# A change to a kernel

A Trainium2 kernel in raw Bass. Each change is traced through the code before it is run; then its result is given, and at the end why.

## The inputs

From the reference program:

~~~python
kernel_name = 'mk_adj_preln_d4_adj_256_30c2d3'
~~~

The reference program's inputs, by name, type and shape:

~~~text
x: float32 [16, 1024, 256]
adj: float32 [16, 1024, 1024]
L0_gnn_W1: float32 [5, 256, 512]
L0_gnn_b1: float32 [5, 512]
L0_gnn_W2: float32 [5, 512, 256]
L0_gnn_b2: float32 [5, 256]
L0_gnn_fusion_w: float32 [5]
L1_gnn_weight: float32 [256, 256]
L1_gnn_bias: float32 [256]
L2_gnn_weight: float32 [512, 256]
L2_gnn_bias: float32 [256]
L3_gnn_epsilon: float32 []
L3_gnn_W1: float32 [256, 1024]
L3_gnn_b1: float32 [1024]
L3_gnn_rms_weight: float32 [1024]
L3_gnn_W2: float32 [1024, 256]
L3_gnn_b2: float32 [256]
~~~

## The kernel

This version passes the check below. Parts that the changes do not touch are left out, as marked.

~~~python
import numpy as np
import concourse.bass as bass
from concourse import mybir
from contextlib import ExitStack
GROUPS = [list(range(25)), [0, 1, 2, 3, 4, 5, 6, 7, 8], [0, 9, 10, 11, 12, 13, 14], [6, 7, 8, 12, 13, 14],
          [3, 4, 5, 9, 10, 11]]
SPACES = [(25, 4, [0]), (15, 8, [1, 2, 3, 4])]
def shape_constants():
    consts = {"identity": np.eye(128, dtype=np.float32)}
    for s, (nodes, per_tile, groups) in enumerate(SPACES):
        rows = nodes * per_tile
        pair = np.zeros((rows, len(groups), rows), np.float32)
# ... lines 13 to 21 left out
def gnn_stack(nc, t_in, out, scratch):
    f32, f32r = mybir.dt.float32, mybir.dt.float32r
    ALU, ACT, AX = mybir.AluOpType, mybir.ActivationFunctionType, mybir.AxisListType
    x_d, adj_d = t_in["x"], t_in["adj"]
    B, N, D = x_d.shape
    H = t_in["L3_gnn_W1"].shape[1]
    H0 = t_in["L0_gnn_W1"].shape[2]
    P = 128
    NT = N // P
    ND = D // P
    NH = H // P
    HALF = N // 2
    TH = NT // 2
    CH = 2 * P
    NC = N // CH
    LN_EPS, DEG_EPS, RMS_EPS = 1e-5, 1e-8, 1e-6
    F0 = SPACES[0][0]
    ctx = ExitStack()
    with ctx:
        def sb(name, shape, dt=f32, scope=ctx):
            return scope.enter_context(nc.sbuf_tensor(name, shape, dt))
        def sem(name):
            return ctx.enter_context(nc.semaphore(name))
        wa_hi, wa_lo = sb("wa_hi", [P, ND, D], f32r), sb("wa_lo", [P, ND, D], f32r)
        wb_hi, wb_lo = sb("wb_hi", [P, 2 * ND, D], f32r), sb("wb_lo", [P, 2 * ND, D], f32r)
# ... lines 47 to 54 stand in the diff
        epsilon_col = sb("epsilon_col", [P, 1])
        ps = ctx.enter_context(nc.psum_tensor("ps", [P, 8, 512], f32))
        AGG, RING, HID, DOWN = (0, 1, 2), (3, 4), (5, 6), 7
# ... lines 58 to 65 left out
        v_fw = sb("v_fw", [P, 4, NG], scope=early)
        v_red = sb("v_red", [P, 4], scope=early)
# ... lines 68 to 82 left out
        VC = max(v["rows"] * v["tiles"] for v in V)
# ... lines 84 to 89 left out
        adj_hi, adj_lo = sb("adj_hi", [P, NT, N], f32r), sb("adj_lo", [P, NT, N], f32r)
        raw = sb("raw", [P, 2, N])
        x = sb("x_rows", [P, NT, D])
        tail = sb("tail", [P, NT, D])
        h_hi, h_lo = sb("h_hi", [P, NT, D], f32r), sb("h_lo", [P, NT, D], f32r)
        y = sb("y", [P, TH, D])
        pt_hi, pt_lo = sb("pt_hi", [P, ND, HALF], f32r), sb("pt_lo", [P, ND, HALF], f32r)
        ht_hi, ht_lo = sb("ht_hi", [P, ND, HALF], f32r), sb("ht_lo", [P, ND, HALF], f32r)
        agg = sb("agg", [P, ND, N])
        ac_hi, ac_lo = sb("ac_hi", [P, ND, CH], f32r), sb("ac_lo", [P, ND, CH], f32r)
# ... lines 100 to 107 stand in the diff
        msq, rms = sb("msq", [P, 2]), sb("rms", [P, 2])
        def f(view):
            return view.bitcast(f32)
        w_in, w_hi_ok, w_ok = sem("w_in"), sem("w_hi_ok"), sem("w_ok")
        const_in, vectors_in, const_ok = sem("const_in"), sem("vectors_in"), sem("const_ok")
# ... lines 113 to 116 left out
        v_deg_pow, v_deg_safe, v_var_ok, v_rstd = sem("v_deg_pow"), sem("v_deg_safe"), sem("v_var_ok"), sem("v_rstd")
        v_ag_ok, v_tr, v_ant = sem("v_ag_ok"), sem("v_tr"), sem("v_ant")
        v_h_ok, v_y_mm, v_y_ok = sem("v_h_ok"), sem("v_y_mm"), sem("v_y_ok")
# ... lines 120 to 126 stand in the diff
        rowsum_ok = sem("rowsum_ok")
        deg_ok, inv_ok = sem("deg_ok"), sem("inv_ok")
        bn_ok, stats_ok = sem("bn_ok"), sem("stats_ok")
        ve_ok, rstd_ok = sem("ve_ok"), sem("rstd_ok")
        y_ok, h_hi_ok, h_ok = sem("y_ok"), sem("h_hi_ok"), sem("h_ok")
        hs_ok = sem("hs_ok")
        agg_mm = sem("agg_mm")
        pt_hi_ok, pt_ok = sem("pt_hi_ok"), sem("pt_ok")
        agg_ok = sem("agg_ok")
        ht_mm, ht_hi_ok = sem("ht_mm"), sem("ht_hi_ok")
# ... lines 137 to 147 stand in the diff
        waits_apart = {e.engine: sem(f"waits_apart_{n}") for n, e in (("sp", nc.sync), ("dve", nc.vector), ("pool", nc.gpsimd))}
        X_DMAS = 3
        RING_USES = 28
        PAIRS = NH // 2
        def upto(graph, per_graph, n):
            return graph * per_graph + n
        def ring_use(graph, n):
            return graph * RING_USES + 8 + n
        ring_of = {("w", 1, 0): 8, ("w", 1, 1): 10, ("ht", 2, 0): 12, ("w", 2, 0): 14, ("ht", 2, 1): 16,
# ... lines 157 to 172 stand in the diff
            for L in (1, 2, 3):
# ... lines 174 to 253 stand in the diff
            for step in prologue_steps():
                do(step, -1, None, True)
            for step, age in body_steps(False, True):
# ... lines 257 to 269 left out
        def wait_apart(engine, semaphore, value):
            engine.wait_ge(semaphore, value)
            engine.sem_inc(waits_apart[engine.engine], 1)
        def bank(n, width=512):
            return ps[:, n, 0:width]
# ... lines 275 to 278 left out
        def _(sp):
# ... lines 280 to 332 left out
            def rows(tensor, graph, lo, hi):
                if isinstance(graph, int):
                    return tensor[graph, lo:hi, :]
                return tensor[bass.ds(graph, 1), lo:hi, :].rearrange("a p n -> (a p) n")
            def do(step, i, j, first):
# ... lines 338 to 348 stand in the diff
                        graph = i + ahead
                        if isinstance(i, int) and i == -1 and tile < 1:
# ... lines 351 to 354 left out
                        elif isinstance(graph, int) and graph == B - 1:
                            pass
                        else:
# ... lines 358 to 363 stand in the diff
            run(sp, do)
            sp.wait_ge(stored, 16 * NC * B)
        @block.gpsimd
        def _(pool):
# ... lines 368 to 383 left out
                r, n = v["rows"], v["ng"] * v["tiles"]
# ... lines 385 to 391 left out
                    last = nc.gpsimd.tensor_tensor(v["deg"][:, 2, k:k + m], v["deg"][:, 1, k:k + m], minus_half[0:r, 0:m], ALU.pow)
# ... lines 393 to 395 left out
            def do(step, i, j, first):
                kind = step[0]
                pro = isinstance(i, int) and i < 0
                if kind == "rstd":
                    _, L, half = step
                    b = i + 1 if L == 1 else i
                    wait_apart(pool, stats_ok, upto(b, 3 * NT, (L - 1) * NT + (half + 1) * TH))
                    k = 2 * (L - 1) + half
                    nc.gpsimd.tensor_scalar(ve[:, :], mv[:, half * TH:(half + 1) * TH, 1], LN_EPS, None, ALU.add).then_inc(ve_ok, 1)
                    pool.wait_ge(ve_ok, upto(b, 6, k + 1))
# ... lines 406 to 440 stand in the diff
                    _, c, p = step
                    if p > 0:
                        n = upto(j, 3 * NC, 3 * c + p)
                        pool.wait_ge(sq_ok, upto(j, PAIRS * NC, PAIRS * c + p + 1))
# ... lines 445 to 453 stand in the diff
        def _(act):
            act.wait_ge(v_fw_sub, 1)
            nc.scalar.activation(v_fw[:, 1, :], v_fw[:, 0, :], ACT.Exp, bias=v_red[:, 1:2], accum_out=v_red[:, 2:3]).then_inc(v_fw_exp, 1)
# ... lines 457 to 462 left out
                r, tiles = v["rows"], v["tiles"]
# ... lines 464 to 486 left out
            def do(step, i, j, first):
# ... lines 488 to 508 left out
                elif kind == "pt":
# ... lines 510 to 512 left out
                    if L < 3:
# ... lines 514 to 517 left out
                        elif not first:
                            act.wait_ge(w_mm, upto(i, 8, 0))
                        nc.scalar.activation(pt_hi[:, d, :], bank(AGG[n % 3]), ACT.Copy).then_inc(pt_hi_ok, 1)
                    else:
# ... lines 522 to 535 stand in the diff
                    n = PAIRS * c + p
                    act.wait_ge(up_mm, upto(j, PAIRS * NC, n + 1))
                    if not (isinstance(j, int) and j == 0 and c == 0):
                        act.wait_ge(act_ok, upto(j, PAIRS * NC, n - PAIRS + p * 0 + 1))
                    src = bank(HID[p % 2]).rearrange("p (a b) -> p a b", b=CH)
                    for q in range(2):
                        k = 2 * p + q
                        last = nc.scalar.activation(hid[:, k, :], src[:, q, :], ACT.Identity, bias=b1_col[:, k:k + 1])
                    last.then_inc(hid_ok, 1)
                    if p == 0:
                        if not (isinstance(j, int) and j == 0 and c == 0):
                            act.wait_ge(col_mm, upto(j, NC, c))
                    elif p > 1:
                        act.wait_ge(sum_ok, upto(j, 3 * NC, 3 * c + p - 1))
                    dst = sq if p else sq_sum
                    for q in range(2):
# ... lines 552 to 564 stand in the diff
            vd = [0]
            def link(ins):
                vd[0] += 1
                ins.then_inc(v_dve, 1)
# ... lines 569 to 576 stand in the diff
                for t in range(v["tiles"]):
                    last = nc.vector.bn_stats(v["st"][:, t, :], v["x"][:, t, :])
                link(last)
# ... lines 580 to 585 left out
                r, tiles, ng = v["rows"], v["tiles"], v["ng"]
# ... lines 587 to 620 left out
                r, tiles = v["rows"], v["tiles"]
# ... lines 622 to 642 left out
            def do(step, i, j, first):
# ... lines 644 to 658 left out
                elif kind == "deg":
# ... lines 660 to 662 left out
                    nc.vector.tensor_scalar(deg[:, 1, :], deg[:, 0, :], DEG_EPS, None, ALU.add).then_inc(deg_ok, 1)
                    dve.wait_ge(deg_ok, upto(i, 1, 1))
                    nc.vector.reciprocal(inv_deg[:, :], deg[:, 1, :]).then_inc(inv_ok, 1)
# ... lines 666 to 676 stand in the diff
                    dve.wait_ge(h_hi_ok, upto(i, 3 * NT, n + 1))
                    nc.vector.scalar_tensor_tensor(out=h_lo[:, t, :], in0=y[:, t % TH, :], scalar=0.0, in1=f(h_hi[:, t, :]),
                                                   op0=ALU.max, op1=ALU.subtract).then_inc(h_ok, 1)
                elif kind == "pt":
                    _, L, c, d = step
                    if L < 3:
# ... lines 683 to 690 stand in the diff
                elif kind == "w":
                    _, L, c, p = step
                    u = ring_use(i, ring_of["w", L, c] + p)
                    dve.wait_ge(w_mm, upto(i, 8, 4 * (L - 1) + 2 * c + p + 1))
                    t0 = c * TH + 2 * p
# ... lines 696 to 699 left out
                    else:
# ... lines 701 to 704 left out
                        dve.wait_ge(relu_ok, upto(i, NT // 2, t0 // 2 + 1))
                        dve.wait_ge(y_ok, upto(i, 3 * NT, NT + t0 + 2))
# ... lines 707 to 728 stand in the diff
                        dve.wait_ge(agg_ok, upto(j, 4, 2 * (c // 2) + 2))
                    if c == 0 and not (isinstance(j, int) and j == 0):
# ... lines 731 to 734 left out
                    src = agg[:, :, c * CH:(c + 1) * CH]
# ... lines 736 to 738 left out
                elif kind == "sumsq":
                    c = step[1]
                    dve.wait_ge(col_mm, upto(j, NC, c + 1))
# ... lines 742 to 773 stand in the diff
                    dve.wait_ge(tail_ok, upto(j, NT, 2 * c + 2))
                    t2 = tail[:, 2 * c:2 * c + 2, :]
                    nc.vector.tensor_tensor(t2, bank(DOWN).rearrange("p (a b) -> p a b", b=D), t2, ALU.add).then_inc(res_ok, 1)
# ... lines 777 to 785 stand in the diff
            pe.wait_ge(const_in, 16 * (1 + 2 * len(V)))
            pe.wait_ge(const_ok, 2)
            done_tr, gidx, use = 0, 0, 0
            for s, v in enumerate(V):
                r, tiles = v["rows"], v["tiles"]
# ... lines 791 to 835 left out
            def ring_wait(u):
                if not (isinstance(u, int) and u < 2):
                    pe.wait_ge(ring_free, u - 1)
# ... lines 839 to 851 left out
            def do(step, i, j, first):
# ... lines 853 to 863 left out
                elif kind == "agg2":
                    _, L, m = step
                    pe.wait_ge(h_ok, upto(i, 3 * NT, (L - 1) * NT + m + 1))
# ... lines 867 to 873 stand in the diff
                        last = agg_unit(L, 0, d, m)
                        if m == NT - 1:
                            last.then_inc(agg_mm, 1)
                elif kind == "agg1":
                    _, L, d, m = step
                    if m == 0:
                        if L == 1 and d == 0:
# ... lines 881 to 898 stand in the diff
                        pe.wait_ge(pt_ok, upto(i, 8, 4 * (L - 1) + 2 * c + 2))
# ... lines 900 to 902 left out
                    for q in range(2):
                        o = bank(RING[p])[:, q * D:(q + 1) * D]
                        at = slice((2 * p + q) * P, (2 * p + q + 1) * P)
# ... lines 906 to 912 left out
                elif kind == "up":
                    _, c, p = step
                    zero = isinstance(j, int) and j == 0 and c == 0
                    if p == 0:
                        pe.wait_ge(ac_ok, upto(j, NC, c + 1))
                        if not zero:
                            pe.wait_ge(msq_ok, upto(j, NC, c))
                            if c == 0:
# ... lines 921 to 927 stand in the diff
                        k = 2 * p + q
                        o = bank(HID[p % 2])[:, q * CH:(q + 1) * CH]
                        for d in range(ND):
                            last = three(o, w1_hi[:, d, k * P:(k + 1) * P], w1_lo[:, d, k * P:(k + 1) * P], ac_hi[:, d, :], ac_lo[:, d, :],
                                         d == 0, d == ND - 1)
                    last.then_inc(up_mm, 1)
                elif kind == "sumsq":
                    c = step[1]
                    pe.wait_ge(sum_ok, upto(j, 3 * NC, 3 * (c + 1)))
                    for q in range(2):
                        for a in range(2):
                            last = nc.tensor.matmul(bank(HID[0])[:, q:q + 1], sq_sum[:, a, q * P:(q + 1) * P], ones[:, 0:1],
                                                    start=(a == 0), stop=(a == 1))
# ... lines 941 to 948 stand in the diff
                    if p == 0 and c > 0:
                        pe.wait_ge(res_ok, upto(j, NC, c))
                    pe.wait_ge(act_ok, upto(j, PAIRS * NC, n + 1))
                    for a in range(2):
                        k = 2 * p + a
                        for q in range(2):
                            at = slice(q * P, (q + 1) * P)
# ... lines 956 to 962 left out
def build(nc, arrays):
    f32 = mybir.dt.float32
    t_in = {n: nc.dram_tensor(f"in_{n}", a.shape, f32, kind="ExternalInput").ap() for n, a in arrays.items()}
    shape = arrays["x"].shape
    out = nc.dram_tensor("out_x", shape, f32, kind="ExternalOutput").ap()
    scratch = nc.dram_tensor("scratch_rows", (shape[0], SPACES[0][0], shape[2]), f32, kind="Internal").ap()
# ... lines 969 to 979 left out
~~~

## The check

Each version is built for the chip and then run in the instruction-level simulator with its race detector on. The run must end, and the outputs must be finite and agree with the reference within bounds. A version can fail by a data race, a semaphore race, a deadlock, NaN or inf, wrong values, a read of memory that it has not written, or a refusal by the build. The simulator fills memory that was never written with NaN and refuses most reads of bytes that still belong to an earlier tile.

## Change 1, to the kernel above

~~~diff
--- before.py
+++ after.py
@@ -47,8 +47,7 @@
         w1_hi, w1_lo = sb("w1_hi", [P, ND, H], f32r), sb("w1_lo", [P, ND, H], f32r)
         w2_hi, w2_lo = sb("w2_hi", [P, NH, D], f32r), sb("w2_lo", [P, NH, D], f32r)
         ident = sb("ident", [P, P])
-        eps_ident = sb("eps_ident", [P, P])
-        ones = sb("ones", [P, P])
+        ones = sb("ones", [P, 1])
         bias1, bias2, bias3 = (sb(n, [P, D]) for n in ("bias1", "bias2", "bias3"))
         b1_col, rmsw_col = sb("b1_col", [P, NH]), sb("rmsw_col", [P, NH])
         minus_half = sb("minus_half", [P, 8])
@@ -100,8 +99,9 @@
         hid = sb("hid", [P, NH, CH])
         sq_sum, sq = sb("sq_sum", [P, 2, CH]), sb("sq", [P, 2, CH])
         act_hi, act_lo = sb("act_hi", [P, 2, 2, CH], f32r), sb("act_lo", [P, 2, 2, CH], f32r)
-        rdiag = sb("rdiag", [P, CH])
-        fixed = sb("fixed", [P, P])
+        rms_rows = sb("rms_rows", [P, 2, P])
+        hs = sb("hs", [P, 2, D])
+        fixed = sb("fixed", [P, 2, P])
         st, mv = sb("st", [P, NT, 6]), sb("mv", [P, NT, 2])
         ve, rstd = sb("ve", [P, TH]), sb("rstd", [P, TH])
         deg, inv_deg = sb("deg", [P, 2, NT]), sb("inv_deg", [P, NT])
@@ -120,7 +120,7 @@
         v_hid_mm, v_hid_ok = sem("v_hid_mm"), sem("v_hid_ok")
         v_ring_mm, v_ring_free = sem("v_ring_mm"), sem("v_ring_free")
         v_acc_in, v_stored, v_done = sem("v_acc_in"), sem("v_stored"), sem("v_done")
-        x_in = sem("x_in")
+        x_in = [sem("x_in0"), sem("x_in1")]
         adj_in = [sem("adj_in0"), sem("adj_in1")]
         tr_mm, adj_hi_ok = sem("tr_mm"), sem("adj_hi_ok")
         ring_free = sem("ring_free")
@@ -137,11 +137,12 @@
         w_mm = sem("w_mm")
         relu_ok = sem("relu_ok")
         xb_ok, tail_ok = sem("xb_ok"), sem("tail_ok")
-        fix_ok = sem("fix_ok")
+        fsum_ok = sem("fsum_ok")
+        fix_hi_ok, fix_ok = sem("fix_hi_ok"), sem("fix_ok")
         ac_hi_ok, ac_ok = sem("ac_hi_ok"), sem("ac_ok")
         up_mm, hid_ok, sq_ok = sem("up_mm"), sem("hid_ok"), sem("sq_ok")
         sum_ok = sem("sum_ok")
-        col_mm, msq_ok, rms_ok, rdiag_ok, bcast_mm = (sem(n) for n in ("col_mm", "msq_ok", "rms_ok", "rdiag_ok", "bcast_mm"))
+        col_mm, msq_ok, rms_ok, rms_rows_ok, bcast_mm = (sem(n) for n in ("col_mm", "msq_ok", "rms_ok", "rms_rows_ok", "bcast_mm"))
         scaled_ok = sem("scaled_ok")
         silu_ok, act_hi_ok, act_ok, down_mm = (sem(n) for n in ("silu_ok", "act_hi_ok", "act_ok", "down_mm"))
         res_ok, stored = sem("res_ok"), sem("stored")
@@ -157,16 +158,15 @@
                    ("w", 2, 1): 18}
         def tr_use(graph, tile, g):
             return ring_use(graph, 2 * tile + g - 8)
-        COST = {"agg2": 1.3, "agg1": 0.65, "tr": 0.45, "w1": 1.3, "w2": 2.6, "ht": 0.45}
-        def mlp_steps(chunk, part):
-            up = [(0.6, ("chunk_split", chunk))] + [(1.4, ("up", chunk, p)) for p in range(PAIRS)]
-            down = [(2.6, ("sumsq", chunk)), (3.2, ("bcast", chunk)), (1.3, ("scale", chunk))]
-            for p in range(PAIRS + 2):
-                if p < PAIRS:
-                    down.append((1.0 if p else 0.6, ("act", chunk, p)))
-                if p >= 2:
-                    down.append((0.5, ("down", chunk, p - 2)))
-            down.append((0.2, ("result", chunk)))
+        COST = {"agg2": 1.3, "agg1": 0.65, "tr": 0.45, "w1": 1.3, "w2": 2.6, "ht": 0.45, "fill": 2.4}
+        def mlp_steps(c, part):
+            up = [(0.6, ("chunk_split", c))] + [(1.4, ("up", c, p)) for p in range(PAIRS)]
+            down = [(2.4, ("sumsq", c)), (0.8, ("rms", c)), (1.3, ("rms_rows", c)), (0.9, ("bcast", c)),
+                    (0.3, ("scale", c, 0)), (0.1, ("silu", c, 0)), (0.1, ("scale", c, 1)), (0.6, ("silu", c, 1)),
+                    (0.6, ("act", c, 0)), (0.1, ("scale", c, 2)), (0.6, ("silu", c, 2)), (0.6, ("act", c, 1)),
+                    (0.3, ("down", c, 0)), (0.1, ("scale", c, 3)), (0.6, ("silu", c, 3)), (0.3, ("act", c, 2)),
+                    (0.3, ("down", c, 1)), (0.6, ("act", c, 3)), (0.3, ("down", c, 2)), (0.6, ("down", c, 3)),
+                    (0.1, ("result", c))]
             return {"up": up, "down": down, "all": up + down}[part]
         def front_steps(nxt):
             o = []
@@ -174,80 +174,93 @@
                 last = L == 3
                 o += [("split", L, 0), ("split", L, 1)]
                 if L > 1:
-                    o += [("w", L - 1, 1, 0), ("w", L - 1, 1, 1)]
-                    o += [("stats", L, t) for t in range(TH, NT)] if L == 1 else []
-                    o += [("rstd", L, 1)]
+                    o += [("fill",), ("w", L - 1, 1, 0), ("split", L, 2)]
+                    o += [("fix", 0), ("fix", 1)] * last
+                    o += [("sum_fix", 2), ("sum_fix", 3)] * last
+                    o += [("w", L - 1, 1, 1), ("split", L, 3), ("rstd", L, 1)]
+                    o += [("fix", 2), ("fix", 3), ("sum_fix", 4), ("sum_fix", 5)] * last
+                    o += [("hs", 0)] * (L == 2)
+                else:
+                    o += [("split", L, 2), ("split", L, 3)]
                 for m in range(NT):
-                    if m + 2 < TH:
-                        o.append(("split", L, m + 2))
                     if L == 2 and m == 1:
-                        o += [("hs", 0), ("ht", 0)]
+                        o.append(("hs", 1))
+                    if m == 1:
+                        o += [("norm", L, t) for t in range(TH, NT)]
                     if m == 2:
-                        o += [("norm", L, t) for t in range(TH, NT)]
-                        o += [("split", L, TH)]
-                    if TH - 1 <= m < NT - 2:
-                        o.append(("split", L, m + 2))
-                    if m == NT - 2:
-                        pass
-                    if last and m % 2 == 0:
-                        o.append(("fix", m))
-                        o.append(("fix", m + 1))
+                        o += [("split", L, t) for t in (TH, TH + 1)]
+                    if m == 4:
+                        o += [("split", L, t) for t in (TH + 2, TH + 3)]
+                    if L == 2 and m == 2:
+                        o.append(("ht", 0))
+                    if L == 2 and m == 4:
+                        o.append(("ht", 1))
+                    if last and m in (4, 6):
+                        o += [("fix", m), ("fix", m + 1)] + [("sum_fix", 6), ("sum_fix", 7)] * (m == 4)
                     o.append(("agg2", L, m))
                     if L == 1:
                         o.append(("tr", 0, TH + m // 2, m % 2))
-                o.append(("pt", L, 0, 0))
-                o.append(("pt", L, 0, 1))
+                    if last and nxt and m == 3:
+                        o += [("tail", t) for t in range(TH)] + [("load_x", 0)]
+                o += [("pt", L, 0, 0), ("pt", L, 0, 1)]
                 if L == 1:
                     o += [("deg",)]
                     o += [("xb", t) for t in range(NT)]
-                if L == 2:
-                    o += [("hs", 1)]
                 if last:
-                    o += [("tail", t) for t in range(NT)] + [("load_x",)] * nxt
-                for m in range(NT):
-                    o.append(("agg1", L, 0, m))
-                    if last and nxt:
-                        o.append(("tr", 1, m // 4, (m // 2) % 2)) if m % 2 == 0 else None
-                    if not last and m == 4:
-                        o += [("w", L, 0, 0), ("w", L, 0, 1)]
-                        if L == 2:
-                            o += [("ht", 1)]
-                        o += [("rstd", L + 1, 0)] + [("norm", L + 1, t) for t in range(TH)]
-                o.append(("pt", L, 1, 0))
-                for m in range(NT):
-                    o.append(("agg1", L, 1, m))
-                    if last and nxt and m % 2 == 0:
-                        o.append(("tr", 1, 2 + m // 4, (m // 2) % 2))
-                o.append(("pt", L, 1, 1))
+                    o += [("mlp_before",)]
+                    o += [("tail", t) for t in range(0 if not nxt else TH, NT)] + [("load_x", 1)] * nxt
+                for d in range(ND):
+                    for m in range(NT):
+                        o.append(("agg1", L, d, m))
+                        if last and nxt and m % 2 == 0:
+                            o.append(("tr", 1, 2 * d + m // 4, (m // 2) % 2))
+                        if last and nxt and d == 1:
+                            o += [("stats", 1, m)] * (m < TH)
+                        if not last and d == 0 and m in (4, 5):
+                            o.append(("w", L, 0, m - 4))
+                            if m == 5:
+                                o += [("rstd", L + 1, 0)]
+                        if L == 2 and d == 0 and m >= 5:
+                            o.append({5: ("hs", 2), 6: ("ht", 2), 7: ("hs", 3)}[m])
+                        if not last and d == 0 and m == 7:
+                            o += [("norm", L + 1, t) for t in range(TH)]
+                        if L == 2 and d == 1 and m == 1:
+                            o += [("ht", 3), ("sum_fix", 0), ("sum_fix", 1)]
+                    o.append(("pt", L, 1, d))
                 if last and nxt:
-                    o += [("stats", 1, t) for t in range(NT)]
-                    o += [("rstd", 1, 0)] + [("norm", 1, t) for t in range(TH)] + [("rstd", 1, 1)]
+                    o += [("rstd", 1, 0)] + [("norm", 1, t) for t in range(TH)]
+                    o += [("stats", 1, t) for t in range(TH, NT)] + [("rstd", 1, 1)]
             return o
+        def merge(front, others, age, until=None):
+            end = next((n for n, step in enumerate(front) if step == until), len(front))
+            cost = [COST.get(step[0] if step[0] != "w" else f"w{step[1]}", 0.0) for step in front]
+            scale = sum(cost[:end]) / max(sum(g for g, _ in others), 1e-9) * 0.98
+            merged, gap, others = [], 0.0, list(others)
+            for n, step in enumerate(front):
+                if n == end:
+                    merged += [(s, age) for _, s in others]
+                    others = []
+                if step[0] not in ("fill", "mlp_before"):
+                    merged.append((step, 0))
+                gap += cost[n]
+                while others and gap >= others[0][0] * scale:
+                    gap -= others[0][0] * scale
+                    merged.append((others.pop(0)[1], age))
+            return merged + [(s, age) for _, s in others]
         def body_steps(with_tail, nxt):
-            others = []
-            if with_tail:
-                others = mlp_steps(0, "down")
-                for c in range(1, NC):
-                    others += mlp_steps(c, "all")
-            merged, gap = [], 0.0
-            for step in front_steps(nxt):
-                if step[0] == "tail" and step[1] == 0:
-                    merged += [(s, 1) for _, s in others]
-                    others = []
-                merged.append((step, 0))
-                gap += COST.get(step[0] if step[0] != "w" else f"w{step[1]}", 0.0)
-                while others and gap >= others[0][0]:
-                    gap -= others[0][0]
-                    merged.append((others.pop(0)[1], 1))
-            assert not others
-            return merged + [(s, 0) for _, s in mlp_steps(0, "up")]
+            others = mlp_steps(0, "down") if with_tail else []
+            for c in range(1, NC if with_tail else 0):
+                others += mlp_steps(c, "all")
+            front = front_steps(nxt)
+            cut = front.index(("mlp_before",))
+            return merge(front[:cut], others, 1) + merge(front[cut:], mlp_steps(0, "up"), 0)
         def epilogue_steps():
             others = mlp_steps(0, "down")
             for c in range(1, NC):
                 others += mlp_steps(c, "all")
             return [(s, 1) for _, s in others]
         def prologue_steps():
-            return [("load_x",)] + [("tr", 1, t, g) for t in range(TH) for g in range(2)] + \
+            return [("load_x", 0), ("load_x", 1)] + [("tr", 1, t, g) for t in range(TH) for g in range(2)] + \
                 [("stats", 1, t) for t in range(NT)] + \
                 [("rstd", 1, 0)] + [("norm", 1, t) for t in range(TH)] + [("rstd", 1, 1)]
         def run(engine, do):
@@ -338,11 +351,15 @@
                 kind = step[0]
                 nxt = i + 1
                 if kind == "load_x":
+                    half = step[1]
                     if not (first and isinstance(i, int) and i < 0):
-                        wait_apart(sp, tail_ok, upto(i, NT, NT))
-                    sp.dma_start(x[0:F0, 0, :], rows(scratch, nxt, 0, F0)).then_inc(x_in, 16)
-                    sp.dma_start(x[F0:P, 0, :], rows(x_d, nxt, F0, P)).then_inc(x_in, 16)
-                    sp.dma_start(x[:, 1:NT, :], rows(x_d, nxt, P, N).rearrange("(t p) d -> p t d", p=P)).then_inc(x_in, 16)
+                        wait_apart(sp, tail_ok, upto(i, NT, (half + 1) * TH))
+                    if half == 0:
+                        sp.dma_start(x[0:F0, 0, :], rows(scratch, nxt, 0, F0)).then_inc(x_in[0], 16)
+                        sp.dma_start(x[F0:P, 0, :], rows(x_d, nxt, F0, P)).then_inc(x_in[0], 16)
+                        sp.dma_start(x[:, 1:TH, :], rows(x_d, nxt, P, HALF).rearrange("(t p) d -> p t d", p=P)).then_inc(x_in[0], 16)
+                    else:
+                        sp.dma_start(x[:, TH:NT, :], rows(x_d, nxt, HALF, N).rearrange("(t p) d -> p t d", p=P)).then_inc(x_in[1], 16)
                 elif kind == "tr":
                     _, ahead, tile, g = step
                     if g == 1:
@@ -358,6 +375,9 @@
                             load_adj(graph + 1, tile + 2 - NT, False)
                 elif kind == "result":
                     c = step[1]
+                    if not (isinstance(j, int) and j == 0 and c == 0):
+                        if c > 0:
+                            wait_apart(sp, stored, upto(j, 16 * NC, 16 * c))
                     wait_apart(sp, res_ok, upto(j, NC, c + 1))
                     sp.dma_start(rows(out, j, c * CH, (c + 1) * CH).rearrange("(t p) d -> p t d", p=P),
                                  tail[:, 2 * c:2 * c + 2, :]).then_inc(stored, 16)
@@ -406,35 +426,35 @@
                     if not (pro and half == 0):
                         pool.wait_ge(y_ok, upto(b, 3 * NT, (L - 1) * NT + half * TH))
                     nc.gpsimd.tensor_tensor(rstd[:, :], ve[:, :], minus_half[:, 0:TH], ALU.pow).then_inc(rstd_ok, 1)
-                elif kind == "norm":
-                    _, L, t = step
-                    half = t // TH
-                    b = i + 1 if (L == 1 and half == 0) else i
-                    n = (L - 1) * NT + t
-                    if t % TH == 0:
-                        wait_apart(pool, rstd_ok, upto(b, 6, 2 * (L - 1) + half + 1))
-                        if L == 3 and half == 0 or L == 2 and half == 1:
-                            wait_apart(pool, ht_mm, upto(b, 4, 4 if L == 3 else 2))
-                    if not (pro and n < TH):
-                        wait_apart(pool, h_ok, upto(b, 3 * NT, n - TH + 1))
-                    nc.gpsimd.tensor_scalar(y[:, t % TH, :], x[:, t, :], mv[:, t, 0:1], rstd[:, t % TH:t % TH + 1],
-                                            ALU.subtract, ALU.mult).then_inc(y_ok, 1)
                 elif kind == "hs":
-                    half = step[1]
-                    if half == 0:
-                        pool.wait_ge(deg_ok, upto(i, 1, 1))
-                    for t in range(half * TH, (half + 1) * TH):
-                        wait_apart(pool, h_ok, upto(i, 3 * NT, NT + t + 1))
-                        nc.gpsimd.tensor_scalar(y[:, t % TH, :], y[:, t % TH, :], 0.0, deg[:, 1, t:t + 1],
+                    pair = step[1]
+                    if pair == 0:
+                        wait_apart(pool, deg_ok, upto(i, 1, 1))
+                    if pair > 0 or not first:
+                        wait_apart(pool, ht_mm, upto(i, TH, pair))
+                    wait_apart(pool, y_ok, upto(i, 3 * NT, NT + 2 * pair + 2))
+                    for t in (2 * pair, 2 * pair + 1):
+                        nc.gpsimd.tensor_scalar(hs[:, t % 2, :], y[:, t % TH, :], 0.0, deg[:, 1, t:t + 1],
                                                 ALU.max, ALU.mult).then_inc(hs_ok, 1)
+                elif kind == "sum_fix":
+                    t = step[1]
+                    n = upto(i, 3 * NT, 3 * t)
+                    if t >= 2 or not first:
+                        wait_apart(pool, fix_ok, upto(i, NT, t - 1))
+                    dh, dl = adj_hi[:, t, t * P:(t + 1) * P], adj_lo[:, t, t * P:(t + 1) * P]
+                    fx = fixed[:, t % 2, :]
+                    nc.gpsimd.tensor_scalar(fx, ident[:, :], epsilon_col[:, 0:1], None, ALU.mult).then_inc(fsum_ok, 1)
+                    for q, part in enumerate((f(dh), f(dl))):
+                        pool.wait_ge(fsum_ok, n + q + 1)
+                        nc.gpsimd.tensor_tensor(fx, fx, part, ALU.add).then_inc(fsum_ok, 1)
                 elif kind == "xb":
                     t = step[1]
                     pool.wait_ge(y_ok, upto(i, 3 * NT, t + 1))
                     nc.gpsimd.tensor_tensor(x[:, t, :], x[:, t, :], bias1[:, :], ALU.add).then_inc(xb_ok, 1)
                 elif kind == "tail":
                     t = step[1]
-                    if not first:
-                        pool.wait_ge(stored, upto(i, 16 * NC, 0))
+                    if not first and t % 2 == 0:
+                        pool.wait_ge(stored, upto(i - 1, 16 * NC, 16 * (t // 2 + 1)))
                     pool.wait_ge(y_ok, upto(i, 3 * NT, 2 * NT + t + 1))
                     nc.gpsimd.tensor_tensor(tail[:, t, :], x[:, t, :], bias3[:, :], ALU.add).then_inc(tail_ok, 1)
                 elif kind == "up":
@@ -445,9 +465,11 @@
                         if p > 1:
                             pool.wait_ge(sum_ok, n - 1)
                         nc.gpsimd.tensor_tensor(sq_sum[:, :, :], sq_sum[:, :, :], sq[:, :, :], ALU.add).then_inc(sum_ok, 1)
-                elif kind == "bcast":
+                elif kind == "rms":
                     c = step[1]
                     pool.wait_ge(msq_ok, upto(j, NC, c + 1))
+                    if c > 0:
+                        pool.wait_ge(rms_rows_ok, upto(j, NC, c))
                     nc.gpsimd.tensor_tensor(rms[:, :], msq[:, :], minus_half[:, 0:2], ALU.pow).then_inc(rms_ok, 1)
             run(pool, do)
         @block.scalar
@@ -522,14 +544,14 @@
                         if not first and c == 0 and d == 0:
                             act.wait_ge(ac_ok, upto(i, NC, 0))
                         nc.scalar.activation(agg[:, d, c * HALF:(c + 1) * HALF], bank(AGG[n % 3]), ACT.Copy).then_inc(agg_ok, 1)
-                elif kind == "ht":
-                    c = step[1]
+                elif kind == "ht" and step[1] % 2:
+                    c = step[1] // 2
+                    act.wait_ge(ht_mm, upto(i, TH, 2 * c + 2))
+                    if c == 1:
+                        act.wait_ge(w_mm, upto(i, 8, 6))
+                    elif not first:
+                        act.wait_ge(w_mm, upto(i, 8, 0))
                     for d in range(ND):
-                        act.wait_ge(ht_mm, upto(i, 4, 2 * c + d + 1))
-                        if c == 1:
-                            act.wait_ge(w_mm, upto(i, 8, 6))
-                        elif not first:
-                            act.wait_ge(w_mm, upto(i, 8, 0))
                         nc.scalar.activation(ht_hi[:, d, :], bank(RING[d]), ACT.Copy).then_inc(ht_hi_ok, 1)
                 elif kind == "up":
                     _, c, p = step
@@ -552,13 +574,26 @@
                         k = 2 * p + q
                         last = nc.scalar.activation(dst[:, q, :], src[:, q, :], ACT.Square, bias=b1_col[:, k:k + 1])
                     last.then_inc(sq_ok, 1)
-                elif kind == "act":
+                elif kind == "fix":
+                    t = step[1]
+                    act.wait_ge(fsum_ok, upto(i, 3 * NT, 3 * t + 3))
+                    if t == 0:
+                        act.wait_ge(agg_mm, upto(i, 12, 8))
+                    nc.scalar.activation(adj_hi[:, t, t * P:(t + 1) * P], fixed[:, t % 2, :], ACT.Copy).then_inc(fix_hi_ok, 1)
+                elif kind == "silu":
                     _, c, p = step
-                    act.wait_ge(scaled_ok, upto(j, 2 * NC, 2 * c + p // 2 + 1))
+                    n = PAIRS * c + p
+                    act.wait_ge(scaled_ok, upto(j, PAIRS * NC, n + 1))
                     for q in range(2):
                         k = 2 * p + q
                         last = nc.scalar.activation(hid[:, k, :], hid[:, k, :], ACT.Silu, scale=rmsw_col[:, k:k + 1])
                     last.then_inc(silu_ok, 1)
+                    act.wait_ge(silu_ok, upto(j, PAIRS * NC, n + 1))
+                    if p >= 2:
+                        act.wait_ge(down_mm, upto(j, PAIRS * NC, n - 1))
+                    elif c > 0:
+                        act.wait_ge(down_mm, upto(j, PAIRS * NC, PAIRS * c))
+                    nc.scalar.activation(act_hi[:, p % 2], hid[:, 2 * p:2 * p + 2, :], ACT.Copy).then_inc(act_hi_ok, 1)
             run(act, do)
         @block.vector
         def _(dve):
@@ -569,8 +604,8 @@
                 dve.wait_ge(v_dve, vd[0])
             dve.wait_ge(const_in, 16 * (1 + 2 * len(V)))
             dve.wait_ge(vectors_in, 16 * 9)
-            nc.vector.reduce_max(v_red[:, 0:1], v_fw[:, 0, :], axis=AX.X)
-            link(nc.vector.tensor_scalar(eps_ident[:, :], ident[:, :], epsilon_col[:, 0:1], None, ALU.mult))
+            link(nc.vector.reduce_max(v_red[:, 0:1], v_fw[:, 0, :], axis=AX.X))
+            dve.wait_ge(const_ok, 2)
             nc.vector.tensor_scalar(v_red[:, 1:2], v_red[:, 0:1], -1.0, None, ALU.mult).then_inc(v_fw_sub, 1)
             dve.wait_ge(v_x_in, 16 * B * len(V))
             for s, v in enumerate(V):
@@ -666,11 +701,28 @@
                     dve.wait_ge(inv_ok, upto(i, 1, 1))
                 elif kind == "stats":
                     _, L, t = step
-                    b = i + 1 if L == 1 else i
+                    if t % 2 == 0:
+                        b = i + 1
+                        if t == 0:
+                            dve.wait_ge(x_in[0], upto(b, 16 * X_DMAS, 16 * X_DMAS))
+                        if t == TH:
+                            dve.wait_ge(x_in[1], upto(b, 16, 16))
+                        layer_stats(b, t, t, pro)
+                elif kind == "norm":
+                    _, L, t = step
+                    half = t // TH
+                    b = i + 1 if (L == 1 and half == 0) else i
                     n = (L - 1) * NT + t
-                    if L == 1 and t == 0:
-                        dve.wait_ge(x_in, upto(b, 16 * X_DMAS, 16 * X_DMAS))
-                    layer_stats(b, n, t, pro)
+                    if t % TH == 0:
+                        dve.wait_ge(rstd_ok, upto(b, 6, 2 * (L - 1) + half + 1))
+                        if L == 2 and half == 1:
+                            dve.wait_ge(hs_ok, upto(b, NT, TH))
+                        if L == 3 and half == 0:
+                            dve.wait_ge(hs_ok, upto(b, NT, NT))
+                    if not (pro and n < TH):
+                        dve.wait_ge(h_ok, upto(b, 3 * NT, n - TH + 1))
+                    nc.vector.tensor_scalar(y[:, t % TH, :], x[:, t, :], mv[:, t, 0:1], rstd[:, t % TH:t % TH + 1],
+                                            ALU.subtract, ALU.mult).then_inc(y_ok, 1)
                 elif kind == "split":
                     _, L, t = step
                     n = (L - 1) * NT + t
@@ -683,8 +735,8 @@
                         n = agg_group(L, c, d)
                         dve.wait_ge(pt_hi_ok, upto(i, 8, n + 1))
                         nc.vector.tensor_tensor(pt_lo[:, d, :], bank(AGG[n % 3]), f(pt_hi[:, d, :]), ALU.subtract).then_inc(pt_ok, 1)
-                elif kind == "ht":
-                    c = step[1]
+                elif kind == "ht" and step[1] % 2:
+                    c = step[1] // 2
                     for d in range(ND):
                         dve.wait_ge(ht_hi_ok, upto(i, 4, 2 * c + d + 1))
                         nc.vector.tensor_tensor(ht_lo[:, d, :], bank(RING[d]), f(ht_hi[:, d, :]), ALU.subtract).then_inc(ring_free, 1)
@@ -707,22 +759,12 @@
                         nc.vector.scalar_tensor_tensor(out=x[:, t0:t0 + 2, :], in0=o, scalar=0.0, in1=x[:, t0:t0 + 2, :],
                                                        op0=ALU.max, op1=ALU.add).then_inc(ring_free, 1)
                     dve.wait_ge(ring_free, u + 1)
-                    for q in range(2):
-                        layer_stats(i, L * NT + t0 + q, t0 + q, False)
+                    layer_stats(i, L * NT + t0, t0, False)
                 elif kind == "fix":
                     t = step[1]
                     dh, dl = adj_hi[:, t, t * P:(t + 1) * P], adj_lo[:, t, t * P:(t + 1) * P]
-                    n = upto(i, 4 * NT, 4 * t)
-                    if t == 0:
-                        dve.wait_ge(agg_mm, upto(i, 12, 8))
-                    nc.vector.tensor_tensor(fixed[:, :], f(dh), f(dl), ALU.add).then_inc(fix_ok, 1)
-                    dve.wait_ge(fix_ok, n + 1)
-                    nc.vector.tensor_tensor(fixed[:, :], fixed[:, :], eps_ident[:, :], ALU.add).then_inc(fix_ok, 1)
-                    dve.wait_ge(fix_ok, n + 2)
-                    nc.vector.tensor_copy(dh, fixed[:, :]).then_inc(fix_ok, 1)
-                    dve.wait_ge(fix_ok, n + 3)
-                    nc.vector.tensor_tensor(dl, fixed[:, :], f(dh), ALU.subtract).then_inc(fix_ok, 1)
-                    dve.wait_ge(fix_ok, n + 4)
+                    dve.wait_ge(fix_hi_ok, upto(i, NT, t + 1))
+                    nc.vector.tensor_tensor(dl, fixed[:, t % 2, :], f(dh), ALU.subtract).then_inc(fix_ok, 1)
                 elif kind == "chunk_split":
                     c = step[1]
                     if c % 2 == 0:
@@ -742,32 +784,25 @@
                     if c > 0:
                         dve.wait_ge(rms_ok, upto(j, NC, c))
                     nc.vector.tensor_scalar(msq[:, :], bank(HID[0], 2), 1.0 / H, RMS_EPS, ALU.mult, ALU.add).then_inc(msq_ok, 1)
-                elif kind == "bcast":
+                elif kind == "rms_rows":
                     c = step[1]
                     dve.wait_ge(rms_ok, upto(j, NC, c + 1))
                     if c > 0:
                         dve.wait_ge(bcast_mm, upto(j, NC, c))
                     for q in range(2):
-                        last = nc.vector.tensor_scalar(rdiag[:, q * P:(q + 1) * P], ident[:, :], rms[:, q:q + 1], None, ALU.mult)
-                    last.then_inc(rdiag_ok, 1)
+                        last = nc.vector.tensor_scalar(rms_rows[:, q, :], ident[:, :], 0.0, rms[:, q:q + 1], ALU.mult, ALU.add)
+                    last.then_inc(rms_rows_ok, 1)
                 elif kind == "scale":
-                    c = step[1]
+                    _, c, p = step
                     dve.wait_ge(bcast_mm, upto(j, NC, c + 1))
-                    dve.wait_ge(hid_ok, upto(j, PAIRS * NC, PAIRS * (c + 1)))
-                    for q in range(2):
-                        part = hid[:, q * NH // 2:(q + 1) * NH // 2, :]
-                        nc.vector.tensor_tensor(part, part, bank(HID[1], CH).unsqueeze(1).broadcast_to([P, NH // 2, CH]),
-                                                ALU.mult).then_inc(scaled_ok, 1)
+                    dve.wait_ge(hid_ok, upto(j, PAIRS * NC, PAIRS * c + p + 1))
+                    part = hid[:, 2 * p:2 * p + 2, :]
+                    nc.vector.tensor_tensor(part, part, bank(HID[1], CH).unsqueeze(1).broadcast_to([P, 2, CH]), ALU.mult).then_inc(scaled_ok, 1)
                 elif kind == "act":
                     _, c, p = step
                     n = PAIRS * c + p
-                    dve.wait_ge(silu_ok, upto(j, PAIRS * NC, n + 1))
-                    if p >= 2:
-                        dve.wait_ge(down_mm, upto(j, PAIRS * NC, n - 1))
-                    src = hid[:, 2 * p:2 * p + 2, :]
-                    nc.vector.tensor_copy(act_hi[:, p % 2], src).then_inc(act_hi_ok, 1)
                     dve.wait_ge(act_hi_ok, upto(j, PAIRS * NC, n + 1))
-                    nc.vector.tensor_tensor(act_lo[:, p % 2], src, f(act_hi[:, p % 2]), ALU.subtract).then_inc(act_ok, 1)
+                    nc.vector.tensor_tensor(act_lo[:, p % 2], hid[:, 2 * p:2 * p + 2, :], f(act_hi[:, p % 2]), ALU.subtract).then_inc(act_ok, 1)
                 elif kind == "result":
                     c = step[1]
                     dve.wait_ge(down_mm, upto(j, PAIRS * NC, PAIRS * (c + 1)))
@@ -777,9 +812,12 @@
             def layer_stats(b, n, t, pro):
                 if not pro and n == 0:
                     dve.wait_ge(y_ok, upto(b, 3 * NT, 0))
-                nc.vector.bn_stats(st[:, t, :], x[:, t, :]).then_inc(bn_ok, 1)
-                wait_apart(dve, bn_ok, upto(b, 3 * NT, n + 1))
-                nc.vector.bn_aggr(mv[:, t, :], st[:, t, :]).then_inc(stats_ok, 1)
+                for q in range(2):
+                    last = nc.vector.bn_stats(st[:, t + q, :], x[:, t + q, :])
+                last.then_inc(bn_ok, 1)
+                wait_apart(dve, bn_ok, upto(b, 3 * NT // 2, n // 2 + 1))
+                for q in range(2):
+                    nc.vector.bn_aggr(mv[:, t + q, :], st[:, t + q, :]).then_inc(stats_ok, 1)
             run(dve, do)
         @block.tensor
         def _(pe):
@@ -867,7 +905,7 @@
                     if m == 0 and L == 1:
                         pe.wait_ge(ring_free, ring_use(i, 0))
                     if L == 3 and m < TH:
-                        pe.wait_ge(fix_ok, upto(i, 4 * NT, 4 * m + 4))
+                        pe.wait_ge(fix_ok, upto(i, NT, m + 1))
                     for d in range(ND):
                         if m == 0:
                             agg_free(i, L, 0, d, first)
@@ -881,18 +919,21 @@
                             pe.wait_ge(ring_free, ring_use(i, 8))
                         agg_free(i, L, 1, d, first)
                         if L == 3 and d == 0:
-                            pe.wait_ge(fix_ok, upto(i, 4 * NT, 4 * NT))
+                            pe.wait_ge(fix_ok, upto(i, NT, NT))
                     last = agg_unit(L, 1, d, m)
                     if m == NT - 1:
                         last.then_inc(agg_mm, 1)
                 elif kind == "ht":
-                    c = step[1]
-                    pe.wait_ge(hs_ok, upto(i, NT, (c + 1) * TH))
+                    pair = step[1]
+                    c, second = divmod(pair, 2)
+                    pe.wait_ge(hs_ok, upto(i, NT, 2 * pair + 2))
                     for d in range(ND):
-                        ring_wait(ring_use(i, ring_of["ht", 2, c] + d))
-                        for q in range(TH):
-                            last = nc.tensor.transpose(bank(RING[d])[:, q * P:(q + 1) * P], y[:, q, d * P:(d + 1) * P], ident[:, :])
-                        last.then_inc(ht_mm, 1)
+                        if not second:
+                            ring_wait(ring_use(i, ring_of["ht", 2, c] + d))
+                        for q in range(2):
+                            at = slice((2 * second + q) * P, (2 * second + q + 1) * P)
+                            last = nc.tensor.transpose(bank(RING[d])[:, at], hs[:, q, d * P:(d + 1) * P], ident[:, :])
+                    last.then_inc(ht_mm, 1)
                 elif kind == "w":
                     _, L, c, p = step
                     if p == 0:
@@ -921,7 +962,7 @@
                                 pe.wait_ge(res_ok, upto(j, NC, 0))
                     elif p == 1:
                         if not zero:
-                            pe.wait_ge(scaled_ok, upto(j, 2 * NC, 2 * c))
+                            pe.wait_ge(scaled_ok, upto(j, PAIRS * NC, PAIRS * c))
                     else:
                         pe.wait_ge(sq_ok, upto(j, PAIRS * NC, PAIRS * c + p - 1))
                     for q in range(2):
@@ -941,8 +982,10 @@
                     last.then_inc(col_mm, 1)
                 elif kind == "bcast":
                     c = step[1]
-                    pe.wait_ge(rdiag_ok, upto(j, NC, c + 1))
-                    nc.tensor.matmul(bank(HID[1], CH), ones[:, :], rdiag[:, :], start=True, stop=True).then_inc(bcast_mm, 1)
+                    pe.wait_ge(rms_rows_ok, upto(j, NC, c + 1))
+                    for q in range(2):
+                        last = nc.tensor.matmul(bank(HID[1])[:, q * P:(q + 1) * P], rms_rows[:, q, :], ident[:, :], start=True, stop=True)
+                    last.then_inc(bcast_mm, 1)
                 elif kind == "down":
                     _, c, p = step
                     n = PAIRS * c + p
~~~

### Trace

1. The diff, in order.
- Buffers: `eps_ident` goes, `ones` shrinks to [P,1], `rdiag` becomes `rms_rows`, `hs` [P,2,D] is new, `fixed` doubles.
- Semaphores: `x_in` splits in two; `fsum_ok`, `fix_hi_ok` and `rms_rows_ok` appear.
- Schedule: new MLP costs and steps; `front_steps` reordered; `merge` scales the costs; `mlp_before` cuts the body.
- SP: `load_x` in halves; `result` gains a `stored` wait.
- Pool: `norm` leaves, `hs` works in pairs into `hs`, `sum_fix` is new, `tail` waits per chunk, `rms` is split off.
- ACT: `ht` on odd pairs, `fix` copy, `silu` plus the `act_hi` copy.
- DVE: `norm` arrives, stats in pairs, `fix` keeps only the low part, `rms_rows`, per-pair `scale`, shorter `act`.
- PE: `ht` by pair, `bcast` as two matmuls, new counts.

2. Shapes. Two tiles of D fill DOWN's 512 columns, so D=256 and ND=2. RING_USES=28 is 16 `tr` uses plus 12 others, so NT=8, N=1024, TH=4, CH=256, NC=4. `sum_ok` counts 3 per chunk, so PAIRS=4, NH=8, H=1024.

3. Space. Change per partition: -512 -508 -1024 +1024 +2048 +512 = +1540 bytes. The printed persistent buffers after the change:
- Weights 4096+8192+16384+16384 = 45056; `ident` and biases 3584, running 48640.
- adj 65536, raw, x, tail 24576, h 16384, y 4096, running 159232.
- pt, ht, agg 24576, ac 4096, hid 8192, sq pair 4096, act 8192, running 208384.
- `rms_rows` 1024, `hs` 2048, `fixed` 1024, running 212480; small columns 504, giving 212984.

The Trainium skill's SBUF page gives about 208 KiB usable, 212992 bytes. The sum is under it by 8 bytes, without any padding or left-out buffer. Whether those cross the limit is not decidable from the printed lines, so H stays as a residual risk.

4. Broadcast of the rms. `rms_rows[:, q, :]` is ident*0 + rms, so row k is constant rms[k]. As stationary operand its transpose times ident gives out[m,n]=rms[n] on every m. That is the old `ones` times diagonal. The two outputs use disjoint columns and each completes alone, so the second start clears only bits. `sumsq` uses `ones[:, 0:1]`, which still exists.

5. Diagonal fix. `sum_fix` gives 3 increments per tile: eps*I, then +hi, then +lo, waiting n+1 and n+2. ACT waits 3t+3 and writes hi; DVE waits `fix_hi_ok` t+1 and writes lo; slot reuse waits `fix_ok` t-1. ACT at t=0 waits `agg_mm` 8, meaning all layer 2 groups, before overwriting adj. `sum_fix` only reads adj, so issuing it in layer 2 is harmless. Sound.

6. Loads and stores. `load_x` 0 waits `tail_ok` 4, `load_x` 1 waits 8. `stats` t=0 waits 48 and t=4 waits 16 on its own semaphore. Storing waits for the preceding chunk's 16, so partial counts of two DMAs do not mix within a graph; `tail` waits chunk t//2 of the graph before.

7. Is the new `hs` pair handshake satisfiable? Pool's `hs` for pair 1 does `wait_apart(pool, ht_mm, upto(i, TH, pair))`, which is 4i+1. Only PE's `("ht", 0)` supplies that increment. DVE's `norm` for L=2 at t=4 does `dve.wait_ge(hs_ok, upto(b, NT, TH))`, value 8i+4. `hs` 0 supplies 2 and `hs` 1 the other 2. Hence DVE's norm needs PE's `ht` 0.

8. Where do these stand? For L=2 the order is: `hs` 1, the four `norm` steps, `agg2` m=1, then at m=2 two splits, `ht` 0, `agg2` m=2. So `norm` waits for a step placed later. Without MLP steps this resolves: PE's `agg2` m=0,1 need `h_ok` of tiles 0 and 1, already split, and at m=0 `pt_ok` counts of `pt` steps placed earlier, so PE reaches `ht` 0. Question: does `merge` put an MLP step after `agg2` m=1 in which PE waits for DVE?

9. Merge sums for `body_steps(True, ...)`. `down` costs 5.4+1.1+1.9+1.3+1.8+0.1 = 11.6, `up` costs 0.6+5.6 = 6.2. Others: 4*11.6 + 3*6.2 = 65.0. Front before the cut:
- L1: agg2 10.4, tr 3.6, agg1 10.4, w1 2.6 = 27.0.
- L2: fill 2.4, w1 2.6, agg2 10.4, ht 1.8, agg1 10.4, w2 5.2 = 32.8.
- L3: fill 2.4, w2 5.2, agg2 10.4 = 18.0.

Total 77.8. Scale = 77.8/65*0.98 = 1.17298.

10. The window. Front cumulative is 27.0+2.4+2.6+1.3 = 33.3 after `agg2` (2,0), and 34.6 after `agg2` (2,1). A step is inserted after the latter if its scaled cumulative lies in (33.3, 34.6]. Others: chunk 0 down ends at 11.6; chunk 1 up at 17.8; then sumsq 20.2, rms 21.0, rms_rows 22.3, bcast 23.2, act0 24.9, act1 26.2, down0 26.5, silu3 27.2, act2 27.5, down1 27.8, act3 28.4, down2 28.7, down3 29.3, result 29.4. Scaled: down1 32.61, act3 33.313, down2 33.66, down3 34.37, result 34.49. Thus act(1,3), down(1,2), down(1,3) and result(1) all land between `agg2` (2,1) and `ht` 0.

11. Follow the queues. PE passes down(1,2), since act(1,2) came earlier. At down(1,3) it executes `pe.wait_ge(act_ok, upto(j, PAIRS * NC, n + 1))` with n=7, value 16j+8. That increment is DVE's act(1,3), which DVE issues only after norm (2,4). DVE is held there for `hs_ok` 8i+4, Pool is held in `hs` 1 for `ht_mm` 4i+1, and PE issues `ht` 0 only after down(1,3). The cycle DVE, Pool, PE, DVE is closed, and every queue issues in program order. ACT's silu(1,3) came earlier and cannot break it.

12. Margin check: act3 misses the earlier slot by 0.013, thin but exact, far above rounding. Had it come earlier, no cycle would exist. The first body has no tail steps and passes; the first body with tail steps reaches the cycle. Its call is in left-out lines of `run`, but age 1 steps exist for it.

13. Later pairs: `hs` 2, `ht` 2, `hs` 3 then norm L=3 follow producer-first order, so no second cycle there.

14. Weighing: the cycle in step 11 is independent of timing, since it follows from fixed queue order. The space total is a smaller risk that would be met at build. The forecast is a hang in the first graph whose body carries the preceding graph's MLP.

Verdict before the run: it deadlocks (chance of passing: 9 in 100).

### Result

The version was refused by the build.

~~~text
AssertionError: ran out of SBUF while allocating tensor mv (dt.float32[128, 8, 2]); need 64B, have 0B (base=229344, top=229344)
  line 1020, in kernel: build(nc, arrays)
  line 1012, in build: gnn_stack(nc, t_in, out, scratch)
  line 105, in gnn_stack: st, mv = sb("st", [P, NT, 6]), sb("mv", [P, NT, 2])
  line 42, in sb: return scope.enter_context(nc.sbuf_tensor(name, shape, dt))
~~~

## Trying a fix

The allocator stands at 229344, its top, when `mv` asks for 64B. Unpadded, the change adds 1540 bytes: `hs` +2048, `rms_rows` for `rdiag` 0, `fixed` +512, `eps_ident` -512, `ones` -508. From `mv` on, 208 bytes are wanted, or 288 if each tensor is rounded up to 32. `rms_rows` needs no own storage: its write follows `rms_ok`, behind `msq_ok`, `col_mm` and all three `sum_ok`, so `sq` has been read. The next write of `sq` follows `up_mm` of `up` 1, behind `scaled_ok` and `bcast_mm`. A view of `sq` frees 1024 bytes and keeps both `fixed` slots. The cycle of trace steps 7 to 11 is also real, so `ht` 0 moves before `hs` 1 and the norms.

~~~diff
--- before.py
+++ after.py
@@ -100,5 +100,5 @@
         sq_sum, sq = sb("sq_sum", [P, 2, CH]), sb("sq", [P, 2, CH])
         act_hi, act_lo = sb("act_hi", [P, 2, 2, CH], f32r), sb("act_lo", [P, 2, 2, CH], f32r)
-        rms_rows = sb("rms_rows", [P, 2, P])
+        rms_rows = sq[:, :, 0:P]
         hs = sb("hs", [P, 2, D])
         fixed = sb("fixed", [P, 2, P])
@@ -185,5 +185,5 @@
                 for m in range(NT):
                     if L == 2 and m == 1:
-                        o.append(("hs", 1))
+                        o += [("ht", 0), ("hs", 1)]
                     if m == 1:
                         o += [("norm", L, t) for t in range(TH, NT)]
@@ -192,6 +192,4 @@
                     if m == 4:
                         o += [("split", L, t) for t in (TH + 2, TH + 3)]
-                    if L == 2 and m == 2:
-                        o.append(("ht", 0))
                     if L == 2 and m == 4:
                         o.append(("ht", 1))
~~~

The 1024 bytes freed exceed the at most 288 still wanted. Waits on both sides of the broadcast protect the shared bytes of `sq`. `ht` 0 needs only `hs` 0 and the earlier ring uses, so `hs` 1 and the norms now follow their producers, wherever `merge` puts the MLP steps. Remaining risks are left-out uses of the narrower `ones`, and a race that the refused build hid. A pass is more likely than not. Chance of passing: 72 in 100.

The patched version failed with a data race.

~~~text
RaceCondition: Single-core race (core 0)
WRITE(ve) without proper synchronization with prior op READ(ve) which is Pool instruction #28, but this WRITE is only synchronized with Pool instructions through #27.
Prior Instruction I-554 :  PL TensorTensor wait:S[ve_ok]>=1 out=[dt.float32@rstd_set:[[4, 128], [1, 4]]] in=[dt.float32@ve_set:[[4, 128], [1, 4]], dt.float32@minus_half_set:[[8, 128], [1, 4]]] op=AluOpType.pow  update:S[rstd_ok]++1
Current Instruction I-557 :  PL TensorScalarPtr out=[dt.float32@ve_set:[[4, 128], [1, 4]]] in=[dt.float32@mv_set+9:[[16, 128], [2, 4]], 0.00001] op0=AluOpType.add reverse0=False op1=AluOpType.bypass reverse1=False apply_transpose=False is_tensor_scalar_addr=False is_scalar_tensor_tensor=False is_tensor_tensor_scan=False negate_second_output=False  update:S[ve_ok]++1
~~~

### A second try, on top of the first

The space fault is gone: the build went through, and a race it hid shows. The race stopped the run before the cycle repair was tested. In the prologue `rstd` 1,0 reads `ve` in its pow (I-554, Pool #28), and `rstd` 1,1 rewrites `ve` (I-557) while synchronized only through #27, whose `ve_ok` the pow waited for. The change moved `norm` from Pool to DVE, and with it Pool's only wait on `rstd_ok`. `stats_ok` does not show that the pow ended, and the `y_ok` wait comes after the write. The repair must make Pool wait for every earlier pow before it writes `ve`: `rstd_ok` at 6b+k, k being `2 * (L - 1) + half`. Placed in `rstd`, it covers all layers and both halves; only the very first use has no earlier pow.

~~~diff
--- before.py
+++ after.py
@@ -420,4 +420,6 @@
                     wait_apart(pool, stats_ok, upto(b, 3 * NT, (L - 1) * NT + (half + 1) * TH))
                     k = 2 * (L - 1) + half
+                    if not (pro and half == 0):
+                        wait_apart(pool, rstd_ok, upto(b, 6, k))
                     nc.gpsimd.tensor_scalar(ve[:, :], mv[:, half * TH:(half + 1) * TH, 1], LN_EPS, None, ALU.add).then_inc(ve_ok, 1)
                     pool.wait_ge(ve_ok, upto(b, 6, k + 1))
~~~

Six pows per graph each add 1 to `rstd_ok`, in the order of k, so 6b+k counts exactly the earlier ones, and all of them stand before the wait in Pool's own queue: no new cycle. In the prologue the value is 1, reached by I-554. The other moved steps still have waits over their reused buffers. What remains is a race or wrong value further on, since the run stopped very early. Chance of passing: 70 in 100.

The patched version passed the check.

The run confirms that the space suffices and that no race or deadlock remains in the simulator; it was not run on a chip. The fix cures the build fault and orders `ve`. `rms_rows` gives up its own storage, and Pool's next write of `ve` now waits until the earlier pow has ended. A single `fixed` slot would also free 512 bytes, but each `sum_fix` would then have to wait for the `fix` of the tile before, while the schedule places `sum_fix` 0 and 1 ahead of any `fix`. The move of `ht` 0 was never tested alone, so the cycle it removes is not proven by a run.

## Why change 1 failed

Every tensor that is alive together must fit under the allocator's top, and the build refuses the first one that does not. The rule comes from the message; the Trainium skill's SBUF page gives only about 208 KiB as usable. Before the change the kernel was 1540 bytes smaller, which left room for `mv` and the columns after it.

The second fault has its own rule, which the race detector applies: between compute instructions like these two, a buffer may be rewritten only once the earlier read of it is known to have ended, also where the same engine does both. Before the change, Pool's `norm` waited for `rstd_ok` between two uses of `ve`, so the pow had ended by the next write.

On a chip. The build refuses this version, so no program exists and nothing reaches a chip.

The trace in hindsight. Step 3 went wrong. Its additions are right (212984), but it measured them against 212992, treated a margin of 8 bytes as "not decidable", and step 14 ranked the space risk low. The list counts 4-byte columns such as `ones` and `epsilon_col` at 4 bytes. If small tensors are padded to 32 bytes, as seems likely, it comes to 213120 and exceeds even 212992. The step itself noted that padding and left-out buffers were missing, and both can only raise the sum.

The cycle of steps 8 to 12 holds on recount: 65.0, 77.8, and act(1,3) at 33.313 against 33.3. No run showed it: the build stopped first, then the race on `ve`, and the patched version passed with `("ht", 0)` before `("hs", 1)`.

No step followed the `rstd_ok` wait that left Pool together with `norm`. Step 1 noted that `norm` moved; asking what its waits had protected for Pool's other steps would have found the race on `ve`.

To carry over. When a change adds buffers to a kernel whose SBUF total comes close to the limit, count each small tensor at a plausible padded size and treat a margin smaller than that padding as a likely refusal. Rank a build refusal ahead of any fault that needs the program to run. When a step moves to another engine, check which buffers of the old engine its waits protected.
